# FFN block: separate buffer for the second ReLU output ahead of the gated Strassen operands, with one weight-sum staging buffer placed in an x1 tile

A Trainium2 kernel in raw Bass, reviewed for correctness before it was run.

## The reference

~~~python
import numpy as np
import jax
import jax.numpy as jnp
def _softmax(x, axis=-1):
    return jax.nn.softmax(x, axis=axis)
def _gelu(x):
    return jax.nn.gelu(x, approximate=True)
def _silu(x):
    return jax.nn.silu(x)
def _sigmoid(x):
    return jax.nn.sigmoid(x)
def _layernorm(x, axis=-1, eps=1e-5):
    m = jnp.mean(x, axis=axis, keepdims=True)
    v = jnp.var(x, axis=axis, keepdims=True)
    return (x - m) / jnp.sqrt(v + eps)
def _scatter_add(tgt, idx, src, axis=0):
    return tgt.at[idx].add(src)
def _segment_sum(src, seg, n):
    return jax.ops.segment_sum(src, seg, n)
kernel_name = 'mk_adj_ffn_d1_adj_256_5c46cc'
def setup_inputs(seed: int = 0):
    np.random.seed(seed)
    _w = jnp.asarray
    def _rec_inputs():
        import jax
        import jax.numpy as jnp
        _gk = jax.random.key(seed)
        x = -0.0002928 + 1 * jax.random.normal(jax.random.fold_in(_gk, 1), (16, 1024, 256), jnp.float32)
        _a = jax.random.bernoulli(jax.random.fold_in(_gk, 2), 0.015625, (16, 1024, 1024))
        _a = jnp.logical_or(_a, jnp.swapaxes(_a, -1, -2))
        _a = jnp.logical_or(_a, jnp.eye(1024, dtype=bool))
        adj = _a.astype(jnp.int32)
        return x, adj
    x, adj = _rec_inputs()
    def _L0_gnn_setup():
        import jax, jax.numpy as jnp
        import numpy as np
        B, N, DIN, DOUT = (16, 1024, 256, 256)
        NEG_SLOPE = 0.2
        key = jax.random.key(seed)
        k1, k2, k3, k4 = jax.random.split(key, 4)
        h = jax.random.normal(k1, (B, N, DIN), dtype=jnp.float32)
        adj_mask = jax.random.randint(k2, (B, N, N), 0, 2, dtype=jnp.int32)
        W = jax.random.normal(k3, (DOUT, DIN), dtype=jnp.float32) * (1.0 / np.sqrt(DIN))
        a = jax.random.normal(k4, (2 * DOUT,), dtype=jnp.float32) * (1.0 / np.sqrt(2 * DOUT))
        return {'h': h, 'adj_mask': adj_mask, 'W': W, 'a': a}
    _L0_gnn_all = _L0_gnn_setup()
    _L0_gnn_in = {k: v for k, v in _L0_gnn_all.items() if k in ('W', 'a', )}
    del _L0_gnn_all
    def _L0_ffn_setup():
        import jax, jax.numpy as jnp
        import numpy as np
        BN_EPS = 0.001
        def _bn(h, g, b, m, v):
            return g * (h - m) * jax.lax.rsqrt(v + BN_EPS) + b
        key = jax.random.key(seed)
        ks = jax.random.split(key, 8)
        B, F, Df = (256, 64, 256)
        E, H, D = (8, 256, 256)
        s1 = 1.0 / np.sqrt(Df)
        s2 = 1.0 / np.sqrt(H)
        return {'x': jax.random.normal(ks[0], (B, F, Df), jnp.float32), 'Wr': jax.random.normal(ks[1], (Df, E), jnp.float32) * s1, 'br': jnp.zeros((E,), jnp.float32), 'W1': jax.random.normal(ks[2], (E, Df, H), jnp.float32) * s1, 'b1': jnp.zeros((E, H), jnp.float32), 'g1': jnp.ones((E, H), jnp.float32), 'be1': jnp.zeros((E, H), jnp.float32), 'm1': jnp.zeros((E, H), jnp.float32), 'v1': jnp.ones((E, H), jnp.float32), 'W2': jax.random.normal(ks[3], (E, H, H), jnp.float32) * s2, 'b2': jnp.zeros((E, H), jnp.float32), 'g2': jnp.ones((E, H), jnp.float32), 'be2': jnp.zeros((E, H), jnp.float32), 'm2': jnp.zeros((E, H), jnp.float32), 'v2': jnp.ones((E, H), jnp.float32), 'Wo': jax.random.normal(ks[4], (E, H, D), jnp.float32) * s2, 'bo': jnp.zeros((E, D), jnp.float32)}
    _L0_ffn_all = _L0_ffn_setup()
    _L0_ffn_in = {k: v for k, v in _L0_ffn_all.items() if k in ('Wr', 'br', 'W1', 'b1', 'g1', 'be1', 'm1', 'v1', 'W2', 'b2', 'g2', 'be2', 'm2', 'v2', 'Wo', 'bo', )}
    del _L0_ffn_all
    return {
        "x": x,
        "adj": adj,
        "L0_gnn_W": _L0_gnn_in["W"],
        "L0_gnn_a": _L0_gnn_in["a"],
        "L0_ffn_Wr": _L0_ffn_in["Wr"],
        "L0_ffn_br": _L0_ffn_in["br"],
        "L0_ffn_W1": _L0_ffn_in["W1"],
        "L0_ffn_b1": _L0_ffn_in["b1"],
        "L0_ffn_g1": _L0_ffn_in["g1"],
        "L0_ffn_be1": _L0_ffn_in["be1"],
        "L0_ffn_m1": _L0_ffn_in["m1"],
        "L0_ffn_v1": _L0_ffn_in["v1"],
        "L0_ffn_W2": _L0_ffn_in["W2"],
        "L0_ffn_b2": _L0_ffn_in["b2"],
        "L0_ffn_g2": _L0_ffn_in["g2"],
        "L0_ffn_be2": _L0_ffn_in["be2"],
        "L0_ffn_m2": _L0_ffn_in["m2"],
        "L0_ffn_v2": _L0_ffn_in["v2"],
        "L0_ffn_Wo": _L0_ffn_in["Wo"],
        "L0_ffn_bo": _L0_ffn_in["bo"],
    }
def reference(x, adj, L0_gnn_W, L0_gnn_a, L0_ffn_Wr, L0_ffn_br, L0_ffn_W1, L0_ffn_b1, L0_ffn_g1, L0_ffn_be1, L0_ffn_m1, L0_ffn_v1, L0_ffn_W2, L0_ffn_b2, L0_ffn_g2, L0_ffn_be2, L0_ffn_m2, L0_ffn_v2, L0_ffn_Wo, L0_ffn_bo):
    import jax
    import jax.numpy as jnp
    def _L0_gnn_ref(h, adj_mask, W, a):
        import jax, jax.numpy as jnp
        import numpy as np
        B, N, DIN, DOUT = (16, 1024, 256, 256)
        NEG_SLOPE = 0.2
        Wh = jnp.einsum('bnd,od->bno', h, W)
        d = Wh.shape[-1]
        a1, a2 = (a[:d], a[d:])
        ei = Wh @ a1
        ej = Wh @ a2
        e = ei[:, :, None] + ej[:, None, :]
        e = jnp.where(e > 0, e, NEG_SLOPE * e)
        e = jnp.where(adj_mask == 0, -jnp.inf, e)
        alpha = jax.nn.softmax(e, axis=-1)
        alpha = jnp.where(jnp.isnan(alpha), 0.0, alpha)
        h_out = jnp.einsum('bij,bjo->bio', alpha, Wh)
        return h_out
    def _L0_ffn_ref(x, Wr, br, W1, b1, g1, be1, m1, v1, W2, b2, g2, be2, m2, v2, Wo, bo):
        import jax, jax.numpy as jnp
        import numpy as np
        BN_EPS = 0.001
        def _bn(h, g, b, m, v):
            return g * (h - m) * jax.lax.rsqrt(v + BN_EPS) + b
        feat = jnp.mean(x, axis=0)
        w = jax.nn.softmax(feat @ Wr + br, axis=-1)
        h = jnp.einsum('bfd,edh->bfeh', x, W1) + b1
        h = jax.nn.relu(_bn(h, g1, be1, m1, v1))
        h = jnp.einsum('bfeh,ehk->bfek', h, W2) + b2
        h = jax.nn.relu(_bn(h, g2, be2, m2, v2))
        y = jnp.einsum('bfeh,ehd->bfed', h, Wo) + bo
        return jnp.einsum('bfed,fe->bfd', y, w)
    x = x + _L0_gnn_ref(_layernorm(x, axis=-1), adj, L0_gnn_W, L0_gnn_a)
    x = x + _L0_ffn_ref(_layernorm(x, axis=-1), L0_ffn_Wr, L0_ffn_br, L0_ffn_W1, L0_ffn_b1, L0_ffn_g1, L0_ffn_be1, L0_ffn_m1, L0_ffn_v1, L0_ffn_W2, L0_ffn_b2, L0_ffn_g2, L0_ffn_be2, L0_ffn_m2, L0_ffn_v2, L0_ffn_Wo, L0_ffn_bo)
    return x
_drawn_inputs = setup_inputs
def setup_inputs(seed=0):
    import zlib
    import numpy as np
    out = dict(_drawn_inputs(seed))
    spreads = {'L0_ffn_br': (0.0, 0.1),
     'L0_ffn_b1': (0.0, 0.43),
     'L0_ffn_g1': (1.0, 0.2),
     'L0_ffn_be1': (0.0, 0.44),
     'L0_ffn_m1': (0.0, 0.424),
     'L0_ffn_v1': (1.0, 0.6),
     'L0_ffn_b2': (0.0, 0.308),
     'L0_ffn_g2': (1.0, 0.2),
     'L0_ffn_be2': (0.0, 0.312),
     'L0_ffn_m2': (0.0, 0.315),
     'L0_ffn_v2': (1.0, 0.6),
     'L0_ffn_bo': (0.0, 0.1)}
    factors = {}
    for name, (base, spread) in spreads.items():
        noise = np.random.default_rng([zlib.crc32(name.encode()), seed]).standard_normal(out[name].shape)
        drawn = base * np.exp(spread * noise) if base else spread * noise
        out[name] = jnp.asarray(drawn.astype(out[name].dtype))
    for name, factor in factors.items():
        out[name] = (out[name] * factor).astype(out[name].dtype)
    return out
~~~

## The kernel before

This version passed the check below.

Parts that the change does not touch are left out, as marked.

~~~python
from contextlib import ExitStack
import concourse.bass as bass
import concourse.mybir as mybir
FP32 = mybir.dt.float32
FP32R = mybir.dt.float32r
INT32 = mybir.dt.int32
ALU = mybir.AluOpType
ACT = mybir.ActivationFunctionType
AX = mybir.AxisListType
P = 128
BANK = 512
LN_EPS = 1e-5
BN_EPS = 1e-3
SLOPE = 0.2
EDGE_UNIT = 2.0 ** -64
TINY = 1e-30
DMA = 16
def wait(eng, sem, value):
    if isinstance(value, int) and value <= 0:
        return
    eng.wait_ge(sem, value)
def bits(ap):
# ... lines 23 to 58 left out
def program(nc, x, adj, W, a, Wr, br, W1, b1, g1, be1, m1, v1, W2, b2, g2, be2, m2, v2, Wo, bo, out):
    B, N, D = x.shape
    E = Wr.shape[1]
    KB = D // P
    TB = N // P
    CT = BANK // P
    CH = N // BANK
    assert B % 2 == 0 and D == 2 * P and CH == 2 and E == 8 and TB == 8
    x1_dram = nc.dram_tensor("x1_scratch", [CH, B, P, CT, D], FP32, kind="Internal").ap()
    w_dram = nc.dram_tensor("w_scratch", [E, CH, BANK], FP32, kind="Internal").ap()
    wo_dram = nc.dram_tensor("wo_scratch", [E, P, 2, 7, P], FP32, kind="Internal").ap()
    persistent = ExitStack()
    with persistent:
        def keep(name, shape, dt=FP32):
            return persistent.enter_context(nc.sbuf_tensor(name, shape, dt))
# ... lines 74 to 83 left out
        def keep_sem(name):
            return persistent.enter_context(nc.semaphore(name))
# ... lines 86 to 92 left out
def attention_block(nc, x, adj, W, a, W1, W2, x1_dram, ident, minus_half, ln_eps, w12_hi, w12_lo, feat_sum,
                    small_dram, small_sb, norm, ffn_x1, ffn_x1_in):
    B, N, D = x.shape
    E = W1.shape[0]
    KB, TB, CT = D // P, N // P, BANK // P
    PAIRS = B // 2
    UT = 2 * TB
    DX = D + 2
    HEADS = TB // 2
    Wr, br, bo, bn1, bn2 = small_dram
    wr_sb, br_sb, bo_sb, bn_scale, bn_shift = small_sb
    EK = E * KB
    NORM_SLOT = UT - 7
    EP = E // PAIRS
    TASKS = 2 * EP
    TASK_SLOTS = UT // TASKS
    assert E % PAIRS == 0 and UT % TASKS == 0
    ctx = ExitStack()
    with ctx:
        def sb(name, shape, dt=FP32):
            return ctx.enter_context(nc.sbuf_tensor(name, shape, dt))
        def ps(name, shape, dt=FP32):
            return ctx.enter_context(nc.psum_tensor(name, shape, dt))
        def sem(name):
            return ctx.enter_context(nc.semaphore(name))
# ... lines 118 to 164 left out
        S = {n: sem(n) for n in names}
# ... lines 166 to 190 left out
        def _(sp):
# ... lines 192 to 219 left out
            def slot(k, u, last):
                ok, t, n = tile_at(k, u, 1, last)
                if ok:
                    wait(sp, S["x1_ready"], n)
                    it = t % TB
                    sp.dma_start(x1_dram[it // CT, 2 * k + t // TB, :, it % CT, :],
                                 x1_sb[t % 4][:, :]).then_inc(x1_stored[t % 4], DMA)
                    if not last and it % 2 == 1:
                        load_x(2 * k + t // TB + 2, t // TB, it // 2)
                ok, t, n = tile_at(k, u, 8, last)
                if ok:
                    wait(sp, S["masked_ready"], n - 2)
                    load_adj(2 * k + t // TB, t % TB, t % 2)
                if u >= 0 and u % TASK_SLOTS == TASK_SLOTS // 2:
                    i = u // TASK_SLOTS + 1
                    if i < TASKS or not last:
                        wait(sp, S["w12_lo_ready"], k * TASKS + (i - 1))
                        load_weights(k + i // TASKS, i % TASKS)
                if last and u == NORM_SLOT - 1:
# ... lines 239 to 254 left out
        def _(pool):
# ... lines 256 to 276 left out
            def split_weights_lo(k, i):
                layer, e = task_at(k, i)
                pool.wait_ge(S["w12_hi_ready"], k * TASKS + (i + 1))
                pool.tensor_tensor(w12_lo[:, layer, e, :], w_stage[i % 2][:, :], bits(w12_hi[:, layer, e, :]),
                                   ALU.subtract).then_inc(S["w12_lo_ready"], 1)
            def slot(k, u, last):
                ok, t, n = tile_at(k, u, 2, last)
# ... lines 284 to 322 left out
            pool.tensor_tensor(bn_rsqrt[:, :, :].rearrange("p i c -> p (i c)"),
                               bn_eps[:, :, :].rearrange("p i c -> p (i c)"),
                               minus_half[:, 0:1].to_broadcast([P, 2 * EK]), ALU.pow).then_inc(S["bn_rsqrt_ready"], 1)
            for u in range(-6, 0):
                slot(0, u, PAIRS == 1)
# ... lines 328 to 334 left out
        def _(pe):
# ... lines 336 to 345 left out
            def head_transpose(b, j, i, turn, first=False):
                xT, _, _ = (first_head if first else later_head)(j)
                if j == 0:
                    wait(pe, S["ej_rows_ready"], b)
                elif not first:
                    pe.wait_ge(S["wh_lo_ready"], b * TB + 2 * j)
# ... lines 352 to 377 left out
            def slot(k, u, last_pair):
# ... lines 379 to 382 left out
                if ok:
                    pe.wait_ge(S["probs_ready"], n)
                    wait(pe, S["pT_lo_ready"], n - 2)
                    for j in range(TB):
                        last = pe.transpose(pT_ps[t % 2][:, j, :], scores[t % 4][:, j * P:(j + 1) * P], ident[:, :])
# ... lines 388 to 391 left out
                if ok:
                    pe.wait_ge(S["pT_lo_ready"], n)
                    wait(pe, S["x1_ready"], n - 2)
                    i, acc = parity(t), attn_ps[:, t % 2, 0:D]
                    for j in range(TB):
# ... lines 397 to 422 left out
        def _(act):
            act.wait_ge(S["wT_ready"], 1)
            act.activation(wx[:, :, :], head_ps[:, :, 0:DX], ACT.Copy).then_inc(S["wx_ready"], 1)
            def head_hT(b, j, first=False):
                xT, hT_j, _ = (first_head if first else later_head)(j)
# ... lines 428 to 444 left out
            def split_weights_hi(k, i):
                layer, e = task_at(k, i)
                act.wait_ge(stage_in[i % 2], DMA * (k * EP + (i // 2 + 1)))
                act.activation(w12_hi[:, layer, e, :], w_stage[i % 2][:, :], ACT.Copy).then_inc(S["w12_hi_ready"], 1)
            def relu(k, u, last):
                ok, t, n = tile_at(k, u, 5, last)
                if ok:
                    act.wait_ge(S["masked_ready"], n)
                    wait(act, S["lrelu_ready"], n - 2)
                    act.activation(upper[t % 2][:, :], scores[t % 4][:, :], ACT.Relu, scale=1.0 - 1.0 / SLOPE,
                                   bias=e_cols[parity(t)][:, (t % TB) ^ 1, 0:1]).then_inc(S["upper_ready"], 1)
            def upper_half(k, u, last):
                ok, t, n = tile_at(k, u, 3, last)
                if ok:
                    act.wait_ge(S["pT_ready"], n)
                    wait(act, S["attn_ready"], n - 2)
                    act.activation(pT_hi[t % 2][:, :, :], pT_ps[t % 2][:, :, :], ACT.Copy) \
                        .then_inc(S["pT_hi_ready"], 1)
            def slot(k, u, last):
# ... lines 464 to 483 left out
                if ok:
                    act.wait_ge(S["lrelu_ready"], n)
                    act.activation(neg_max[:, c], row_max[:, c], ACT.Copy, scale=-1.0).then_inc(S["negmax_ready"], 1)
                if post:
                    act.wait_ge(S["x1_negmean_ready"], pn)
# ... lines 489 to 512 left out
        def _(dve):
# ... lines 514 to 535 left out
            def head_wh(b, j, i, first=False):
                _, _, acc = (first_head if first else later_head)(j)
                for c in range(2):
# ... lines 539 to 543 left out
                    dve.scalar_tensor_tensor(wh_lo[i][:, t, :], acc[:, 1 - c, 0:D], rstd, bits(wh_hi[i][:, t, :]),
                                             ALU.mult, ALU.subtract).then_inc(S["wh_lo_ready"], 1)
            def slot(k, u, last):
                head = head_at(k, u, last)
# ... lines 548 to 553 left out
                if ok:
# ... lines 555 to 560 left out
                    dve.tensor_tensor_reduce(out=scores[c][:, :], in0=upper[t % 2][:, :], in1=scores[c][:, :],
                                             scale=SLOPE / EDGE_UNIT, scalar=-0.5 * SLOPE / EDGE_UNIT,
                                             op0=ALU.subtract, op1=ALU.max, accum_out=row_max[:, c:c + 1]) \
                        .then_inc(S["lrelu_ready"], 1)
                else:
                    if post:
                        invert_sum(pc, pn)
                if post:
# ... lines 569 to 571 left out
                    dve.wait_ge(S["n1_ready"], pn)
                    dve.scalar_tensor_tensor(x1_sb[pc][:, :], attn_ps[:, pt % 2, 0:D], row_inv[:, pc:pc + 1],
                                             x_sb[parity(pt)][:, pt % TB, :], ALU.mult, ALU.add,
                                             accum_out=x1_sum[:, pc:pc + 1]).then_inc(S["x1_ready"], 1)
# ... lines 576 to 578 left out
                if ok:
                    dve.wait_ge(adj_in[t % 2], DMA * (k * (UT // 2) + (t // 2 + 1)))
                    if t % TB == 0:
                        dve.wait_ge(S["ej_rows_ready"], 2 * k + (t // TB + 1))
                    wait(dve, S["pT_ready"], n - 4)
                    dve.scalar_tensor_tensor(scores[t % 4][:, :], adj_sb[t % 2][:, :], 0.0, ej_rows[parity(t)][:, :],
                                             ALU.is_equal, ALU.add).then_inc(S["masked_ready"], 1)
                ok, t, n = tile_at(k, u, 3, last)
                if ok:
                    if stats:
                        dve.wait_ge(S["xs_stat"], 2 * ((2 * k + stats[0]) * HEADS + stats[1] + 1))
                    dve.wait_ge(S["pT_hi_ready"], n)
                    wait(dve, S["attn_ready"], n - 2)
                    dve.tensor_tensor(pT_lo[t % 2][:, :, :], pT_ps[t % 2][:, :, :], bits(pT_hi[t % 2][:, :, :]),
                                      ALU.subtract).then_inc(S["pT_lo_ready"], 1)
                if stats:
                    head_mean_var(2 * k + stats[0], stats[1], ok)
# ... lines 596 to 612 left out
            def batch_norms():
                dve.wait_ge(S["bn_rsqrt_ready"], 1)
                for i in range(2):
                    dve.tensor_tensor(bn_scale[i][:, :], bn_rsqrt[:, i, :], bn_cols[i][:, GAMMA, :], ALU.mult) \
                        .then_inc(S["bn_scale_ready"], 1)
                    dve.tensor_tensor(bn_diff[:, i, :], bn_cols[i][:, BIAS, :], bn_cols[i][:, MEAN, :], ALU.subtract) \
                        .then_inc(S["bn_diff_ready"], 1)
                for i in range(2):
# ... lines 621 to 627 left out
            BIAS, GAMMA, BETA, MEAN, VAR = range(5)
# ... lines 629 to 640 left out
            if PAIRS > 1:
                with dve.Fori(0, PAIRS - 1) as k:
                    for u in range(UT):
                        slot(k, u, False)
            for u in range(UT):
                slot(PAIRS - 1, u, True)
def ffn_block(nc, B, Wo, x1_dram, w_dram, wo_dram, out, ident, minus_half, node_table, w12_hi, w12_lo,
              wr_sb, br_sb, bo_sb, bn_scale, bn_shift, norm, x1_first, x1_first_in):
    TB, D = node_table.shape[1], node_table.shape[2]
    E, KB = wr_sb.shape[2], D // P
    CT, CH = BANK // P, TB * P // BANK
    TILES = B * CH
    NS = TILES * E
    HALF = BANK // 2
    Z1, Z2 = 4, 2
    XB = 4
    assert B >= 3 and KB == 2 and CT == 4 and CH == 2
    B12, B11, B22, B21, T1, T3, T2, T4 = range(8)
    A21, A11, A22, A12, S1, S3, S2, S4 = range(8)
    P1, P6, P2, P7, P5, P4, P3 = range(7)
    U3, U4, C22, C21, C12 = range(5)
    PRODUCTS = ((P1, A11, B11), (P2, A12, B21), (P5, S1, T1), (P7, S3, T3), (P6, S2, T2), (P3, S4, B22), (P4, A22, T4))
    OPENERS = (P1, P2, P5, P3)
    ctx = ExitStack()
    with ctx:
        def sb(name, shape, dt=FP32):
            return ctx.enter_context(nc.sbuf_tensor(name, shape, dt))
        def ps(name, banks):
            return ctx.enter_context(nc.psum_tensor(name, [P, banks, BANK], FP32))
        def sem(name):
            return ctx.enter_context(nc.semaphore(name))
        gate = [sb(f"gate_row{i}", [P, BANK]) for i in range(2)]
        wo_ops = [sb(f"wo_ops{i}", [P, 2, 7, P], FP32R) for i in range(2)]
        wo_sums = [sb(f"wo_sums{i}", [P, 8, P]) for i in range(2)]
        logits, expd, w_sb = (sb(f"gate_{n}", [P, TB, E]) for n in ("logits", "expd", "w"))
        top, total, inv = (sb(f"gate_{n}", [P, TB]) for n in ("top", "total", "inv"))
        x1_sb = [x1_first] + [sb(f"ffn_x1{i}", [P, CT, D]) for i in range(1, XB)]
        half_shift, shift = sb("ffn_half_shift", [P, CT]), sb("ffn_shift", [P, CT])
        xT_hi = [sb(f"xT_hi{i}", [P, KB, BANK], FP32R) for i in range(2)]
        xT_lo = [sb(f"xT_lo{i}", [P, KB, BANK], FP32R) for i in range(2)]
        h1 = sb("h1", [P, KB, BANK])
        h1_hi = [sb(f"h1_hi{i}", [P, KB, BANK], FP32R) for i in range(2)]
        h1_lo = [sb(f"h1_lo{i}", [P, KB, BANK], FP32R) for i in range(2)]
        h2 = sb("h2_sums", [P, 8, HALF])
        h2_hi = [sb(f"h2_hi{i}", [P, 7, HALF], FP32R) for i in range(2)]
        h2_lo = [sb(f"h2_lo{i}", [P, 7, HALF], FP32R) for i in range(2)]
        prod = sb("products", [P, 7, HALF])
        comb = sb("combined", [P, 5, HALF])
        h2_rows = h2[:, 0:4, :].rearrange("p (k n) c -> p k (n c)", k=KB)
        wT_sb = comb[0:E, 0:4, :].rearrange("e c n -> e (c n)")
        featT = w_bo = node_table
        z_ps, m_ps, turn_ps = ps("z_ps", 3), ps("m_ps", 4), ps("turn_ps", 1)
        turn = turn_ps[:, 0, :]
        z1_bank, z2_bank = (0, 1), (2, 0)
        def m_at(q):
            return m_ps[:, q // 2, (q % 2) * HALF:(q % 2 + 1) * HALF]
        x1_in = [x1_first_in] + [sem(f"ffn_x1_in{i}") for i in range(1, XB)]
        stored = [sem(f"ffn_stored{i}") for i in range(XB)]
        sums_in = [sem(f"wo_sums_in{i}") for i in range(2)]
        ops_in, ops_stored = [sem(f"wo_ops_in{i}") for i in range(2)], [sem(f"wo_ops_stored{i}") for i in range(2)]
        w_stored, gate_in = sem("w_stored"), [sem(f"gate_in{i}") for i in range(2)]
        names = """xT_psum xT_hi_ready xT_lo_ready half_shift_ready mean_rstd_ready shift_ready
            z1_ready h1_ready h1_hi_ready h1_lo_ready z2_ready relu2_ready gated_ready t13_ready t2_ready t4_ready
            h2_hi_ready h2_lo_ready step_done prod_ready comb_ready out_psum out_ready last_ready
            featT_psum featT_ready logits_psum logits_ready top_ready centred_ready exp_ready total_ready
            inv_ready w_ready wT_psum wT_ready table_psum table_ready
            wo_sum_ready wo_hi_ready wo_lo_ready""".split()
        S = {n: sem(f"ffn_{n}") for n in names}
        COMBINES = 4
        def is_step(s):
            return 0 <= s < NS
        def tile_due(u, at, ahead):
            t = u // E + ahead
            return t if u % E == at and 0 <= t < TILES else None
        block = ctx.enter_context(nc.Block())
        @block.sync
        def _(sp):
            def load_sums(e):
                for m in range(KB):
                    sp.dma_start(wo_sums[e % 2][:, (1 - m):4:2, :],
                                 Wo[e].rearrange("(k p) d -> p k d", p=P)[:, :, m * P:(m + 1) * P]) \
                        .then_inc(sums_in[e % 2], DMA)
            def load_gate(s):
                sp.dma_start(gate[s % 2][:, :], w_dram[s % E, (s // E) % CH].partition_broadcast(P)) \
                    .then_inc(gate_in[s % 2], DMA)
            def load_x1(t):
                sp.dma_start(x1_sb[t % XB][:, :, :], x1_dram[t % CH, t // CH]).then_inc(x1_in[t % XB], DMA)
            def rows_out(t):
                return out[t // CH].rearrange("(c s p) d -> c p s d", c=CH, p=P)[t % CH]
            def slot(u):
                e = u + 1
                if 0 <= e < E:
                    sp.wait_ge(S["wo_lo_ready"], e + 1)
                    sp.dma_start(wo_dram[e], bits(wo_ops[e % 2][:, :, :, :])).then_inc(ops_stored[e % 2], DMA)
                    if e + 2 < E:
                        load_sums(e + 2)
                s = u + 1
                if E <= s < NS:
                    sp.wait_ge(S["step_done"], s - 1)
                    if s < E + 2:
                        sp.wait_ge(ops_stored[s % 2], DMA * (E // 2))
                    sp.dma_start(bits(wo_ops[s % 2][:, :, :, :]), wo_dram[s % E]).then_inc(ops_in[s % 2], DMA)
                t = tile_due(u, 6, -1)
                if t is not None:
                    sp.wait_ge(S["out_ready"], 2 * (t + 1))
                    sp.dma_start(rows_out(t), x1_sb[t % XB][:, :, :]).then_inc(stored[t % XB], DMA)
                t = tile_due(u, 0, 2)
                if t is not None:
                    wait(sp, stored[t % XB], DMA * (t // XB))
                    load_x1(t)
                s = u + Z2 + 2
                if u >= -Z2 and s < NS:
                    sp.wait_ge(S["gated_ready"], s - 1)
                    load_gate(s)
            for e in range(2):
# ... lines 756 to 765 left out
            for i, h in enumerate((1, 0)):
                rows = slice(h * CT // 2, (h + 1) * CT // 2)
                sp.wait_ge(S["out_ready"], 2 * t + (i + 1))
                sp.dma_start(rows_out(t)[:, rows, :], x1_sb[t % XB][:, rows, :]).then_inc(stored[t % XB], DMA)
            for i in range(XB):
                sp.wait_ge(stored[i], DMA * (TILES // XB + (1 if i == t % XB else 0)))
# ... lines 772 to 774 left out
        def _(pool):
            def weight_sums(e):
                s, done = wo_sums[e % 2], 4 * e
                pool.wait_ge(sums_in[e % 2], DMA * KB * (e // 2 + 1))
                for dst, left, right, op in ((S1, A21, A22, ALU.add), (S3, A21, A11, ALU.subtract),
                                             (S2, S1, A11, ALU.subtract), (S4, A12, S2, ALU.subtract)):
                    if dst == S2:
                        pool.wait_ge(S["wo_sum_ready"], done + 1)
# ... lines 783 to 807 left out
        def _(pe):
# ... lines 809 to 846 left out
            def slot(u):
                s = u + Z2
                if is_step(s):
                    pe.wait_ge(S["h1_lo_ready"], s + 1)
                    wait(pe, S["relu2_ready"], 2 * s - 1)
                    z_layer(1, s % E, 0, h1_hi[s % 2], h1_lo[s % 2])
                    if is_step(s + 1):
                        pe.wait_ge(S["h1_ready"], 2 * (s + 1) + 1)
                    else:
                        pe.wait_ge(S["relu2_ready"], 2 * s)
                    z_layer(1, s % E, 1, h1_hi[s % 2], h1_lo[s % 2])
                if u == -2:
# ... lines 859 to 861 left out
                for d in range(KB):
                    t = tile_due(u, 1 + d, 1)
                    if t is not None and u >= 0:
                        pe.wait_ge(norm.xn_ready, t + 1)
                        if d == 0:
                            wait(pe, S["out_ready"], 2 * (t - 2))
                        else:
                            pe.wait_ge(S["xT_lo_ready"], 2 * t + 1)
                        transpose_x(turn, d)
                for h in range(2):
                    t = tile_due(u, 3 + h, -1)
                    if t is not None:
                        pe.wait_ge(S["comb_ready"], COMBINES * (t + 1))
                        if h == 0:
                            wait(pe, S["xT_lo_ready"], 2 * min(t + 3, TILES))
                        else:
                            pe.wait_ge(S["out_ready"], 2 * t + 1)
                        transpose_y(turn, h)
                s = u
                if is_step(s):
                    pe.wait_ge(S["h2_lo_ready"], s + 1)
                    if s < E:
                        pe.wait_ge(S["wo_lo_ready"], s + 1)
# ... lines 885 to 888 left out
                    elif s % E == 0:
                        pe.wait_ge(S["prod_ready"], 2 * (s // E))
                    y_layer(s % E, wo_ops[s % 2], h2_hi[s % 2], h2_lo[s % 2])
                s = u + Z1
                if is_step(s):
                    i = (s // E) % 2
                    if s % E == 0:
                        pe.wait_ge(S["xT_lo_ready"], 2 * (s // E + 1))
                    wait(pe, S["relu2_ready"], 2 * (s - 1))
                    wait(pe, S["h1_ready"], 2 * (s - 1) + 1)
                    z_layer(0, s % E, 0, xT_hi[i], xT_lo[i])
                    wait(pe, S["h1_ready"], 2 * s)
                    z_layer(0, s % E, 1, xT_hi[i], xT_lo[i])
            transpose_x(turn, 0)
            transpose_x(z_ps[:, 2, :], 1)
            for it in range(TB):
                for d in range(KB):
                    at = (it * KB + d) * P
                    last = pe.transpose(m_ps[:, at // BANK, at % BANK:at % BANK + P],
                                        node_table[:, it, d * P:(d + 1) * P], ident[:, :])
            last.then_inc(S["featT_psum"], 1)
# ... lines 910 to 916 left out
            for u in range(1 - Z1, NS):
                slot(u)
            for i, (h, acc) in enumerate(((1, turn), (0, z_ps[:, 2, :]))):
                pe.wait_ge(S["last_ready"], (5, 8)[i])
                transpose_y(acc, h)
        @block.scalar
        def _(act):
            def upper_x(acc, t, d):
                act.wait_ge(S["xT_psum"], 2 * t + (d + 1))
                act.activation(xT_hi[t % 2][:, d, :], acc, ACT.Copy).then_inc(S["xT_hi_ready"], 1)
            def normalise(t):
                act.wait_ge(S["shift_ready"], t)
                wait(act, S["xT_psum"], 2 * t)
                for s in range(CT):
                    last = act.activation(norm.xn[:, s, :], x1_sb[t % XB][:, s, :], ACT.Identity,
                                          bias=shift[:, s:s + 1], scale=norm.rstd[:, s:s + 1])
                last.then_inc(norm.xn_ready, 1)
            def copy_gate():
                act.wait_ge(S["wT_psum"], 1)
                act.activation(wT_sb, m_ps[0:E, 0:2, :].rearrange("e k c -> e (k c)"), ACT.Copy) \
                    .then_inc(S["wT_ready"], 1)
            def copy_gate_bias():
                act.wait_ge(S["table_psum"], 1)
                for i in range(2):
                    last = act.activation(w_bo[:, i * CT:(i + 1) * CT, :].rearrange("p t d -> p (t d)"),
                                          m_ps[:, 2 * i:2 * i + 2, :].rearrange("p k c -> p (k c)"), ACT.Copy)
                last.then_inc(S["table_ready"], 1)
            def bn_relu(dst, src, layer, e, m):
                col = slice(e * KB + m, e * KB + m + 1)
                return act.activation(dst, src, ACT.Relu, bias=bn_shift[layer][:, col], scale=bn_scale[layer][:, col])
            def first_relu(s, m):
                if is_step(s):
                    act.wait_ge(S["z1_ready"], 2 * s + (m + 1))
                    wait(act, S["h1_lo_ready"], s)
                    bn_relu(h1[:, m, :], z_ps[:, z1_bank[m], :], 0, s % E, m).then_inc(S["h1_ready"], 1)
            def second_upper(s):
                if is_step(s):
                    act.wait_ge(S["t4_ready"], s + 1)
                    wait(act, S["step_done"], s - 1)
                    act.activation(h2_hi[s % 2][:, :, :], h2[:, 1:8, :], ACT.Copy).then_inc(S["h2_hi_ready"], 1)
            def weight_upper(e):
                act.wait_ge(S["wo_sum_ready"], 4 * (e + 1))
                wait(act, S["step_done"], e - 1)
                wait(act, ops_stored[e % 2], DMA * (e // 2))
                act.activation(wo_ops[e % 2][:, 0, :, :], wo_sums[e % 2][:, 1:8, :], ACT.Copy) \
                    .then_inc(S["wo_hi_ready"], 1)
            def slot(u):
                first_relu(u + Z1 - 1, 1)
                s = u + Z2
                if is_step(s):
                    wait(act, S["h2_lo_ready"], s)
                    for m in range(KB):
                        act.wait_ge(S["z2_ready"], 2 * s + (m + 1))
                        bn_relu(h2_rows[:, m, :], z_ps[:, z2_bank[m], :], 1, s % E, m).then_inc(S["relu2_ready"], 1)
                s = u + Z1 - 1
                if is_step(s):
                    act.wait_ge(S["h1_ready"], 2 * (s + 1))
                    wait(act, S["z2_ready"], 2 * (s - 1))
                    act.activation(h1_hi[s % 2][:, :, :], h1[:, :, :], ACT.Copy).then_inc(S["h1_hi_ready"], 1)
                if u == -2:
                    copy_gate()
                if u == -1:
                    copy_gate_bias()
                first_relu(u + Z1, 0)
                t = tile_due(u, E - 1, 0)
                if t is not None and u >= 0 and t < TILES - 1:
                    act.wait_ge(S["step_done"], E * (t + 1))
                    wait(act, S["out_psum"], 2 * t)
                    act.activation(prod[:, 0:4, :].rearrange("p q c -> p (q c)"),
                                   m_ps[:, 0:2, :].rearrange("p k c -> p (k c)"), ACT.Copy).then_inc(S["prod_ready"], 1)
                for d in range(KB):
                    t = tile_due(u, 1 + d, 1)
                    if t is not None and u >= 0:
                        upper_x(turn, t, d)
                second_upper(u + Z2)
                t = tile_due(u, 0, 1)
                if t is not None and u >= 0:
                    normalise(t)
                if -2 <= u and u + 2 < E:
                    weight_upper(u + 2)
            upper_x(turn, 0, 0)
            upper_x(z_ps[:, 2, :], 0, 1)
            act.wait_ge(S["featT_psum"], 1)
            for i in range(2):
                last = act.activation(featT[:, i * CT:(i + 1) * CT, :].rearrange("p t d -> p (t d)"),
                                      m_ps[:, 2 * i:2 * i + 2, :].rearrange("p k c -> p (k c)"), ACT.Copy,
                                      scale=float(D) ** 0.5 / B)
            last.then_inc(S["featT_ready"], 1)
# ... lines 1005 to 1010 left out
        def _(dve):
            def lower_x(acc, t, d):
                dve.wait_ge(S["xT_hi_ready"], 2 * t + (d + 1))
                dve.tensor_tensor(xT_lo[t % 2][:, d, :], acc, bits(xT_hi[t % 2][:, d, :]), ALU.subtract) \
                    .then_inc(S["xT_lo_ready"], 1)
            def add_out(acc, t, half):
                rows = x1_sb[t % XB][:, half * CT // 2:(half + 1) * CT // 2, :].rearrange("p s d -> p (s d)")
                dve.tensor_tensor(rows, acc, rows, ALU.add).then_inc(S["out_ready"], 1)
            def residual(t, half):
                dve.wait_ge(norm.xn_ready, t + 1)
                part, at = slice(half * CT // 2, (half + 1) * CT // 2), (t % CH) * CT + half * CT // 2
                rows = x1_sb[t % XB][:, part, :]
                dve.tensor_tensor(rows, rows, w_bo[:, at:at + CT // 2, :], ALU.add)
            def spread(ap):
                return ap.unsqueeze(1).to_broadcast([P, 2, HALF])
            def combine(t, part):
                def put(dst, left, right):
                    dve.tensor_tensor(dst, left, right, ALU.add).then_inc(S["comb_ready"], 1)
                if part == 0:
                    dve.wait_ge(S["prod_ready"], 2 * (t + 1))
                    put(prod[:, P6:P6 + 2, :], spread(prod[:, P1, :]), prod[:, P6:P6 + 2, :])
                    dve.wait_ge(S["comb_ready"], COMBINES * t + 1)
                    put(comb[:, U3:U3 + 2, :], spread(prod[:, P6, :]), prod[:, P7:P7 + 2, :])
                else:
                    dve.wait_ge(S["comb_ready"], COMBINES * t + 2)
                    put(comb[:, C22:C22 + 2, :], spread(comb[:, U3, :]), prod[:, P5:P5 + 2, :])
                    put(comb[:, C12, :], comb[:, U4, :], prod[:, P3, :])
            def slot(u):
                e = u + 1
                if 0 <= e < E:
                    dve.wait_ge(S["wo_hi_ready"], e + 1)
                    dve.tensor_tensor(wo_ops[e % 2][:, 1, :, :], wo_sums[e % 2][:, 1:8, :],
                                      bits(wo_ops[e % 2][:, 0, :, :]), ALU.subtract).then_inc(S["wo_lo_ready"], 1)
                for i in range(2):
                    t = tile_due(u, i, -1)
                    if t is not None:
                        combine(t, i)
                    t = tile_due(u, 2 + i, 1)
                    if t is not None and u >= 0:
                        lower_x(turn, t, i)
                    t = tile_due(u, 4 + i, -1)
                    if t is not None:
                        dve.wait_ge(S["out_psum"], 2 * t + (i + 1))
                        add_out(turn, t, i)
                    t = tile_due(u, 4 + i, 1)
                    if t is not None and u >= 0:
                        residual(t, i)
                t = tile_due(u, 6, 2)
                if t is not None:
                    norm.statistics(dve, x1_sb[t % XB], x1_in[t % XB], t // XB + 1)
                s = u + Z2 - 1
                if is_step(s):
                    dve.wait_ge(S["h2_hi_ready"], s + 1)
                    dve.wait_ge(S["t4_ready"], s + 1)
                    dve.tensor_tensor(h2_lo[s % 2][:, :, :], h2[:, 1:8, :], bits(h2_hi[s % 2][:, :, :]), ALU.subtract) \
                        .then_inc(S["h2_lo_ready"], 1)
                s = u + Z2
                if is_step(s):
                    dve.wait_ge(gate_in[s % 2], DMA * (s // 2 + 1))
                    dve.wait_ge(S["relu2_ready"], 2 * (s + 1))
                    dve.tensor_tensor(h2_rows, h2_rows, gate[s % 2][:, :].unsqueeze(1).to_broadcast([P, KB, BANK]),
                                      ALU.mult).then_inc(S["gated_ready"], 1)
                s = u + Z1 - 1
                if is_step(s):
                    dve.wait_ge(S["h1_hi_ready"], s + 1)
                    dve.tensor_tensor(h1_lo[s % 2][:, :, :], h1[:, :, :], bits(h1_hi[s % 2][:, :, :]), ALU.subtract) \
                        .then_inc(S["h1_lo_ready"], 1)
                s = u + Z2
                if is_step(s):
                    dve.wait_ge(S["gated_ready"], s + 1)
                    dve.tensor_tensor(h2[:, T1:T1 + 2, :], spread(h2[:, B12, :]), h2[:, B11:B11 + 2, :],
                                      ALU.subtract).then_inc(S["t13_ready"], 1)
                    dve.wait_ge(S["t13_ready"], s + 1)
                    dve.tensor_tensor(h2[:, T2, :], h2[:, B22, :], h2[:, T1, :], ALU.subtract) \
                        .then_inc(S["t2_ready"], 1)
                    dve.wait_ge(S["t2_ready"], s + 1)
                    dve.tensor_tensor(h2[:, T4, :], h2[:, B21, :], h2[:, T2, :], ALU.subtract) \
                        .then_inc(S["t4_ready"], 1)
                t = tile_due(u, 6, 2)
                if t is not None:
                    norm.mean_var(dve, t + 1, False)
                t = tile_due(u, E - 1, 0)
                if t is not None and t < TILES - 1:
                    dve.wait_ge(S["step_done"], E * (t + 1))
                    wait(dve, S["out_psum"], 2 * t)
                    dve.tensor_copy(prod[:, P5:P3 + 1, :].rearrange("p q c -> p (q c)"),
                                    m_ps[:, 2:4, :].rearrange("p k c -> p (k c)")[:, 0:3 * HALF]) \
                        .then_inc(S["prod_ready"], 1)
            def softmax():
                dve.wait_ge(S["logits_psum"], 1)
                dve.tensor_tensor(expd[:, :, :], turn_ps[:, 0, 0:TB * E].rearrange("p (t e) -> p t e", e=E),
                                  br_sb[:, :].unsqueeze(1).to_broadcast([P, TB, E]), ALU.add) \
                    .then_inc(S["logits_ready"], 1)
                dve.wait_ge(S["logits_ready"], 1)
                dve.tensor_reduce(top[:, :], expd[:, :, :], AX.X, ALU.max).then_inc(S["top_ready"], 1)
                dve.wait_ge(S["top_ready"], 1)
                dve.tensor_tensor(logits[:, :, :], expd[:, :, :], top[:, :].unsqueeze(2).to_broadcast([P, TB, E]),
                                  ALU.subtract).then_inc(S["centred_ready"], 1)
                dve.wait_ge(S["exp_ready"], 1)
                dve.tensor_reduce(total[:, :], expd[:, :, :], AX.X, ALU.add).then_inc(S["total_ready"], 1)
                dve.wait_ge(S["total_ready"], 1)
                dve.reciprocal(inv[:, :], total[:, :]).then_inc(S["inv_ready"], 1)
                dve.wait_ge(S["inv_ready"], 1)
                dve.tensor_tensor(w_sb[:, :, :], expd[:, :, :], inv[:, :].unsqueeze(2).to_broadcast([P, TB, E]),
                                  ALU.mult).then_inc(S["w_ready"], 1)
            for d, acc in enumerate((turn, z_ps[:, 2, :])):
                lower_x(acc, 0, d)
            slot(-Z1)
            softmax()
            for u in range(1 - Z1, NS):
# ... lines 1121 to 1141 left out
            last_sum(comb[:, C12, :], comb[:, U4, :], P3)
            for i, (h, acc) in enumerate(((1, turn), (0, z_ps[:, 2, :]))):
                dve.wait_ge(S["out_psum"], 2 * t + (i + 1))
                add_out(acc, t, h)
def n_par(t):
    return t % 2
INPUTS = ["x", "adj", "L0_gnn_W", "L0_gnn_a", "L0_ffn_Wr", "L0_ffn_br",
          "L0_ffn_W1", "L0_ffn_b1", "L0_ffn_g1", "L0_ffn_be1", "L0_ffn_m1", "L0_ffn_v1",
          "L0_ffn_W2", "L0_ffn_b2", "L0_ffn_g2", "L0_ffn_be2", "L0_ffn_m2", "L0_ffn_v2", "L0_ffn_Wo", "L0_ffn_bo"]
def kernel(**inputs):
# ... lines 1152 to 1156 left out
    for name in INPUTS:
        array = np.ascontiguousarray(inputs[name])
        arrays[f"in_{name}"] = array
        args.append(nc.dram_tensor(f"in_{name}", array.shape, mybir.dt.from_np(array.dtype), kind="ExternalInput").ap())
    args.append(nc.dram_tensor("out", arrays["in_x"].shape, FP32, kind="ExternalOutput").ap())
# ... lines 1162 to 1165 left out
~~~

## The change

The change lets ScalarE start the second-layer ReLU of the next step before VectorE has finished splitting the current step's Strassen operands. The ReLU now writes its own buffer `h2`, and the gate multiply moves the result into `g2`, which holds the blocks and their sums. ScalarE therefore waits only for the previous gate multiply, through `gated_ready`. The 4 KiB per partition for the new buffer comes from placing `wo_sums[1]` in `x1_sb[3]`, which is idle while the output weights are being prepared.

~~~diff
--- before.py
+++ after.py
@@ -670,24 +670,25 @@
         def sem(name):
             return ctx.enter_context(nc.semaphore(name))
         gate = [sb(f"gate_row{i}", [P, BANK]) for i in range(2)]
         wo_ops = [sb(f"wo_ops{i}", [P, 2, 7, P], FP32R) for i in range(2)]
-        wo_sums = [sb(f"wo_sums{i}", [P, 8, P]) for i in range(2)]
         logits, expd, w_sb = (sb(f"gate_{n}", [P, TB, E]) for n in ("logits", "expd", "w"))
         top, total, inv = (sb(f"gate_{n}", [P, TB]) for n in ("top", "total", "inv"))
         x1_sb = [x1_first] + [sb(f"ffn_x1{i}", [P, CT, D]) for i in range(1, XB)]
+        wo_sums = [sb("wo_sums0", [P, 8, P]), x1_sb[3][:, :, :].rearrange("p s (h d) -> p (s h) d", d=P)]
         half_shift, shift = sb("ffn_half_shift", [P, CT]), sb("ffn_shift", [P, CT])
         xT_hi = [sb(f"xT_hi{i}", [P, KB, BANK], FP32R) for i in range(2)]
         xT_lo = [sb(f"xT_lo{i}", [P, KB, BANK], FP32R) for i in range(2)]
         h1 = sb("h1", [P, KB, BANK])
         h1_hi = [sb(f"h1_hi{i}", [P, KB, BANK], FP32R) for i in range(2)]
         h1_lo = [sb(f"h1_lo{i}", [P, KB, BANK], FP32R) for i in range(2)]
-        h2 = sb("h2_sums", [P, 8, HALF])
+        h2 = sb("h2", [P, KB, BANK])
+        g2 = sb("h2_sums", [P, 8, HALF])
         h2_hi = [sb(f"h2_hi{i}", [P, 7, HALF], FP32R) for i in range(2)]
         h2_lo = [sb(f"h2_lo{i}", [P, 7, HALF], FP32R) for i in range(2)]
         prod = sb("products", [P, 7, HALF])
         comb = sb("combined", [P, 5, HALF])
-        h2_rows = h2[:, 0:4, :].rearrange("p (k n) c -> p k (n c)", k=KB)
+        h2_rows = g2[:, 0:4, :].rearrange("p (k n) c -> p k (n c)", k=KB)
         wT_sb = comb[0:E, 0:4, :].rearrange("e c n -> e (c n)")
         featT = w_bo = node_table
         z_ps, m_ps, turn_ps = ps("z_ps", 3), ps("m_ps", 4), ps("turn_ps", 1)
         turn = turn_ps[:, 0, :]
@@ -952,9 +953,9 @@
             def second_upper(s):
                 if is_step(s):
                     act.wait_ge(S["t4_ready"], s + 1)
                     wait(act, S["step_done"], s - 1)
-                    act.activation(h2_hi[s % 2][:, :, :], h2[:, 1:8, :], ACT.Copy).then_inc(S["h2_hi_ready"], 1)
+                    act.activation(h2_hi[s % 2][:, :, :], g2[:, 1:8, :], ACT.Copy).then_inc(S["h2_hi_ready"], 1)
             def weight_upper(e):
                 act.wait_ge(S["wo_sum_ready"], 4 * (e + 1))
                 wait(act, S["step_done"], e - 1)
                 wait(act, ops_stored[e % 2], DMA * (e // 2))
@@ -963,12 +964,12 @@
             def slot(u):
                 first_relu(u + Z1 - 1, 1)
                 s = u + Z2
                 if is_step(s):
-                    wait(act, S["h2_lo_ready"], s)
+                    wait(act, S["gated_ready"], s)
                     for m in range(KB):
                         act.wait_ge(S["z2_ready"], 2 * s + (m + 1))
-                        bn_relu(h2_rows[:, m, :], z_ps[:, z2_bank[m], :], 1, s % E, m).then_inc(S["relu2_ready"], 1)
+                        bn_relu(h2[:, m, :], z_ps[:, z2_bank[m], :], 1, s % E, m).then_inc(S["relu2_ready"], 1)
                 s = u + Z1 - 1
                 if is_step(s):
                     act.wait_ge(S["h1_ready"], 2 * (s + 1))
                     wait(act, S["z2_ready"], 2 * (s - 1))
@@ -1061,15 +1062,15 @@
                 s = u + Z2 - 1
                 if is_step(s):
                     dve.wait_ge(S["h2_hi_ready"], s + 1)
                     dve.wait_ge(S["t4_ready"], s + 1)
-                    dve.tensor_tensor(h2_lo[s % 2][:, :, :], h2[:, 1:8, :], bits(h2_hi[s % 2][:, :, :]), ALU.subtract) \
+                    dve.tensor_tensor(h2_lo[s % 2][:, :, :], g2[:, 1:8, :], bits(h2_hi[s % 2][:, :, :]), ALU.subtract) \
                         .then_inc(S["h2_lo_ready"], 1)
                 s = u + Z2
                 if is_step(s):
                     dve.wait_ge(gate_in[s % 2], DMA * (s // 2 + 1))
                     dve.wait_ge(S["relu2_ready"], 2 * (s + 1))
-                    dve.tensor_tensor(h2_rows, h2_rows, gate[s % 2][:, :].unsqueeze(1).to_broadcast([P, KB, BANK]),
+                    dve.tensor_tensor(h2_rows, h2[:, :, :], gate[s % 2][:, :].unsqueeze(1).to_broadcast([P, KB, BANK]),
                                       ALU.mult).then_inc(S["gated_ready"], 1)
                 s = u + Z1 - 1
                 if is_step(s):
                     dve.wait_ge(S["h1_hi_ready"], s + 1)
@@ -1077,15 +1078,15 @@
                         .then_inc(S["h1_lo_ready"], 1)
                 s = u + Z2
                 if is_step(s):
                     dve.wait_ge(S["gated_ready"], s + 1)
-                    dve.tensor_tensor(h2[:, T1:T1 + 2, :], spread(h2[:, B12, :]), h2[:, B11:B11 + 2, :],
+                    dve.tensor_tensor(g2[:, T1:T1 + 2, :], spread(g2[:, B12, :]), g2[:, B11:B11 + 2, :],
                                       ALU.subtract).then_inc(S["t13_ready"], 1)
                     dve.wait_ge(S["t13_ready"], s + 1)
-                    dve.tensor_tensor(h2[:, T2, :], h2[:, B22, :], h2[:, T1, :], ALU.subtract) \
+                    dve.tensor_tensor(g2[:, T2, :], g2[:, B22, :], g2[:, T1, :], ALU.subtract) \
                         .then_inc(S["t2_ready"], 1)
                     dve.wait_ge(S["t2_ready"], s + 1)
-                    dve.tensor_tensor(h2[:, T4, :], h2[:, B21, :], h2[:, T2, :], ALU.subtract) \
+                    dve.tensor_tensor(g2[:, T4, :], g2[:, B21, :], g2[:, T2, :], ALU.subtract) \
                         .then_inc(S["t4_ready"], 1)
                 t = tile_due(u, 6, 2)
                 if t is not None:
                     norm.mean_var(dve, t + 1, False)
~~~

## The check

The check is the build for the chip, then a run in the instruction-level simulator with its race detector on. The run must end, and the outputs must be finite and agree with the reference within bounds. The ways it can end:

A. it passes
B. a data race: two accesses to the same memory (SBUF, PSUM or DRAM) that nothing orders, a PSUM bank conflict among them
C. a semaphore race: a wait that different increments can meet, or an increment or clear that is not ordered with a wait and can change what the wait sees
D. deadlock or hang: instructions wait on each other for ever, whether the build finds the cycle, the simulator stops, or the run times out
E. NaN or inf turns up in an output or on the way
F. wrong values: finite, but they differ from the reference by more than the check allows
G. a read of memory that was never written or still holds another tile's data, or an access out of bounds
H. the build refuses the kernel: no space, an operand or instruction that the hardware rules do not allow, or a check of the builder such as low-precision accumulation
I. the chip stops the program with an error

## The review, before the run

**g2 reuse on VectorE (least trusted).** The old ReLU waited for `h2_lo_ready`, so the gate multiply of step s was ordered by semaphores behind the `h2_lo` split of step s-1. That chain is gone.
- In VectorE slot u = s-2, the split of s-1 reads `g2[:, 1:8, :]`. The gate multiply of s then writes `g2[:, 0:4, :]`, so rows 1 to 3 overlap.
- The waits between them are `gate_in` and `relu2_ready >= 2*(s+1)`. Through `gated_ready >= s` and `z2_ready`, these reach back only to VectorE slot s-3. Only VectorE's program order separates the two accesses.
- This is a write after a read on one strict-FIFO engine. The earlier instruction streams its reads before the later one can write. The hazard the Trainium skill's VectorE page reports as measured is a same-engine read after write, and those all keep self-waits: `gated_ready`, `t13_ready`, `t2_ready`, `t4_ready`.
- A detector that demands a semaphore here as well would report a race. That is the main residual risk.

**g2 against ScalarE.** `second_upper(s-1)` reads `g2[:, 1:8, :]`. The split of s-1 waits for `h2_hi_ready >= s` before the gate multiply of s, so this pair is ordered. The T1/T3, T2 and T4 writes follow `gated_ready >= s+1`. ScalarE reads `g2` for step s only after `t4_ready >= s+1`.

**New h2.**
- ReLU of s writes after `gated_ready >= s`, so the gate multiply of s-1 has finished reading.
- VectorE reads after `relu2_ready >= 2*(s+1)`, which covers both halves.
- At s = 0 the helper skips the wait, and nothing has used the buffer yet.
- The new wait is weaker than the old one, since the gate multiply of s-1 precedes its `h2_lo`. It cannot add a deadlock cycle.
- Only VectorE increments `gated_ready`, once per step.

**Other orderings that might have leaned on the old wait.**
- `h2_hi[s % 2]` is guarded by `step_done >= s-1`, and `h2_lo[s % 2]` follows through `h2_hi_ready`.
- PSUM banks 0 and 2 are guarded by `relu2_ready` and `h1_ready`, whose counts are unchanged.
- The gate rows reload after `gated_ready >= s-1`, the last reader of that parity.
- `h1` still uses `h1_lo_ready`.

**wo_sums[1] in x1_sb[3].**
- The staging is used for odd e, last at e = 7.
- The steady loader brings in tile u//8 + 2 when u%8 is 0, so tile 3 is loaded at u = 8. Its `stored` wait is zero, so another line has to order it.
- SP slot u = 6 executes `sp.wait_ge(S["wo_lo_ready"], e + 1)` with e = 7, which is 8. That follows VectorE's last read of `wo_sums[1]`, which waited for `wo_hi_ready >= 8`.
- ScalarE in turn waited for `wo_sum_ready >= 32`, which covers every Pool operation and, through `sums_in`, the staging DMA.
- SP is sequential, so `load_x1(3)` at u = 8 comes after all of them.
- No earlier use of tile 3 is visible: statistics at u = 6 take tile 2, and those for tile 3 come at u = 14. The omitted SP prologue would have to preload tile 3 to break this. A single load per tile, as `x1_in` counts it, argues against that.

**Shapes and space.**
- `x1_sb[3]` is [128, 4, 256]. The rearrangement gives [128, 8, 128] with a mergeable stride of 128 elements.
- The view takes the same integer and slice indexing as the handle did, including `(1 - m):4:2`. A stepped slice on an AP is a small build risk.
- `wo_sums1` freed 8*128*4 = 4096 bytes per partition, and `h2` takes 2*512*4 = 4096. The total is unchanged.
- `h2_rows`, `h2[:, :, :]` and the broadcast gate are all [128, 2, 512].

**Initialisation and numerics.** Every `g2` row is written before it is read: rows 0 to 3 by the gate, 4 to 7 by the sums. The arithmetic is the same, with the product out of place. All visible Strassen reads were renamed to `g2`.

Chances: A 73%, B 17%, C 1%, D 2%, E 1%, F 1%, G 1%, H 4%, I 0%.

Forecast: A.

## The result

The version failed with a data race.

~~~text
RaceCondition: Single-core race (core 0)
WRITE(h2_sums) without proper synchronization with prior op READ(h2_sums) which is DVE instruction #1271, but this WRITE is only synchronized with DVE instructions through #1265.
Prior Instruction I-24939 : DVE TensorTensor wait:S[ffn_t4_ready]>=1 out=[dt.float32r@h2_lo0_set:[[1792, 128], [1, 1792]]] in=[dt.float32@h2_sums_set+256:[[2048, 128], [1, 1792]], dt.float32@h2_hi0_set:[[1792, 128], [1, 1792]]] op=AluOpType.subtract  update:S[ffn_h2_lo_ready]++1
Current Instruction I-24942 : DVE TensorTensor wait:S[ffn_relu2_ready]>=4 out=[dt.float32@h2_sums_set:[[2048, 128], [1, 1024]]] in=[dt.float32@h2_set:[[1024, 128], [1, 1024]], dt.float32@gate_row1_set:[[512, 128], [0, 2], [1, 512]]] op=AluOpType.mult  update:S[ffn_gated_ready]++1
Prior Instruction Traceback:
  File
~~~

## The repair

A later version passed the same check. Against the failing version:

~~~diff
--- before.py
+++ after.py
@@ -1063,18 +1063,19 @@
                 if is_step(s):
                     dve.wait_ge(S["h2_hi_ready"], s + 1)
                     dve.wait_ge(S["t4_ready"], s + 1)
                     dve.tensor_tensor(h2_lo[s % 2][:, :, :], g2[:, 1:8, :], bits(h2_hi[s % 2][:, :, :]), ALU.subtract) \
                         .then_inc(S["h2_lo_ready"], 1)
                 s = u + Z2
                 if is_step(s):
                     dve.wait_ge(gate_in[s % 2], DMA * (s // 2 + 1))
                     dve.wait_ge(S["relu2_ready"], 2 * (s + 1))
+                    wait(dve, S["h2_lo_ready"], s)
                     dve.tensor_tensor(h2_rows, h2[:, :, :], gate[s % 2][:, :].unsqueeze(1).to_broadcast([P, KB, BANK]),
                                       ALU.mult).then_inc(S["gated_ready"], 1)
                 s = u + Z1 - 1
                 if is_step(s):
                     dve.wait_ge(S["h1_hi_ready"], s + 1)
                     dve.tensor_tensor(h1_lo[s % 2][:, :, :], h1[:, :, :], bits(h1_hi[s % 2][:, :, :]), ALU.subtract) \
                         .then_inc(S["h1_lo_ready"], 1)
                 s = u + Z2
                 if is_step(s):
~~~

## Why

**The pair.** Both instructions in the message are VectorE instructions on `h2_sums`, the tensor the code calls `g2`.
- The prior one waits for `S[ffn_t4_ready]>=1` and writes `h2_lo0`. With `dve.wait_ge(S["t4_ready"], s + 1)` that is the split of step 0, reading `g2[:, 1:8, :]` (offset 256, 1792 elements).
- The current one waits for `S[ffn_relu2_ready]>=4` and reads `gate_row1`. With `2 * (s + 1)` that is the gate multiply of step 1, writing `g2[:, 0:4, :]` (1024 elements from offset 0).
- Rows 1 to 3, elements 256 to 1023, belong to both.

The split runs for `s = u + Z2 - 1` and the gate multiply for `s = u + Z2`, with `Z2` equal to 2. Both fall in slot u = -1, the split first. It is the first slot in which both are steps.

**Why it was ordered before.** ScalarE's ReLU of step s began with `wait(act, S["h2_lo_ready"], s)`. VectorE's wait for `relu2_ready >= 2*(s+1)` therefore implied that the split of s-1 had completed. For s = 1 the chain was: split of step 0, `h2_lo_ready >= 1`, ReLU of step 1, `relu2_ready >= 4`, gate multiply of step 1. That wait covered, among others, two hazards: ScalarE writing over the split's input, and VectorE's multiply writing over it in place.

**What the change removed.** The ReLU got its own buffer, so the first hazard went away and the wait became `wait(act, S["gated_ready"], s)`. For s = 1 it is met by the gate multiply of step 0, one VectorE slot earlier. The multiply now writes `g2`, which the split still reads, so the second hazard stayed and lost its order. The remaining waits do not supply it. `gate_in` concerns a DMA into the gate row, and `relu2_ready` no longer passes through `h2_lo_ready`. The tool says this: the write is "only synchronized with DVE instructions through #1265", while the reader is #1271. Program order on one engine does not satisfy the detector here.

**The repair.** Its only change is `wait(dve, S["h2_lo_ready"], s)` before the gate multiply. Each split increments that semaphore once, so value s means the split of s-1 has completed. At s = 0 the helper skips the wait. It cannot block for ever, because the split that meets it stands earlier in the same VectorE slot. ScalarE keeps its weaker wait, so the ReLU can still overlap the split. The line restores a real completion order, so within the checker's rules it is a cure.

Nothing else differs between the failing and the passing version. So `wo_sums[1]` in `x1_sb[3]` and the renaming to `g2` have nothing to do with the failure. The new `h2` and the ReLU's new wait could also stay, once VectorE had a wait of its own in place of the order that the ReLU's old wait had given.

**Not settled.** The message does not say which code line #1265 is. Whether the later T1/T3, T2 and T4 writes would also have been reported is not shown; in the repaired version they follow the same wait.

## On a chip

Harm on a chip is not shown. The Trainium skill's VectorE page ("VectorE: DVE Perf Modes") reports stale data for a same-engine read after a write with no semaphore between them, but says nothing measured about two instructions where the later overwrites what the earlier reads. ScalarE and VectorE queues are strict FIFO by the skill's PSUM page, so the split probably reads first; that is an inference, and the run shows only the checker's objection.

## The review in hindsight

The review found the exact pair. It named rows 1 to 3, saw that the old chain was gone, and said "Only VectorE's program order separates the two accesses." It gave B 17% and chose A.

The step that went wrong is resting the forecast on "This is a write after a read on one strict-FIFO engine. The earlier instruction streams its reads before the later one can write." That argues about the machine, while the check is a race detector. In choosing A, the review took the skill's measured read-after-write hazard as the limit of what needs a wait. Its own next line, "A detector that demands a semaphore here as well would report a race", left the deciding question open.

The passing code pointed to the answer. In the FFN slot, VectorE's copy into `prod[:, P5:P3 + 1, :]` is preceded by `wait(dve, S["out_psum"], 2 * t)`. The earlier readers of that part of `prod` in the printed code are VectorE's own `combine` instructions. In its slots TensorE reaches the output transposes of a tile t only after `pe.wait_ge(S["comb_ready"], COMBINES * (t + 1))`. If `out_psum` counts those transposes, as its waits suggest (the increment is in omitted lines), the wait carries VectorE's own reads back to VectorE before it overwrites them. The old `h2_lo_ready` wait did the same for the in-place gate multiply. Removing the only chain of that kind for this pair was reason to put B first.

## What to carry to other kernels

When a wait is loosened because one buffer has been split off, list every pair of accesses the old wait ordered, including pairs on another engine that it ordered only through a chain. Then find the wait that now orders each pair that still shares memory. In this hand-synchronised code the race detector did not accept VectorE's program order alone between a read and a later overwrite: such an overwrite needs a semaphore path from the earlier read or an explicit drain, even when the reader stands just above it.
